# Banded attention products rewritten as paired 64-row half-array matmuls, with PSUM banks, evacuation and phase order reassigned around them

A Trainium2 kernel in raw Bass for eight cores, reviewed for correctness before it was run.

## The reference

~~~python
import numpy as np
import jax
import jax.numpy as jnp
def _softmax(x, axis=-1):
    return jax.nn.softmax(x, axis=axis)
def _gelu(x):
    return jax.nn.gelu(x, approximate=True)
def _silu(x):
    return jax.nn.silu(x)
def _sigmoid(x):
    return jax.nn.sigmoid(x)
def _layernorm(x, axis=-1, eps=1e-5):
    m = jnp.mean(x, axis=axis, keepdims=True)
    v = jnp.var(x, axis=axis, keepdims=True)
    return (x - m) / jnp.sqrt(v + eps)
def _scatter_add(tgt, idx, src, axis=0):
    return tgt.at[idx].add(src)
def _segment_sum(src, seg, n):
    return jax.ops.segment_sum(src, seg, n)
kernel_name = 'mk_prb_d1_jaxref_1024_ac2e21'
def setup_inputs(seed: int = 0):
    np.random.seed(seed)
    _w = jnp.asarray
    def _L0_attn_setup():
        import math
        import jax, jax.numpy as jnp
        import numpy as np
        NUM_HEADS = 8
        ATTN_STD = np.array([1.0, 2.0, 4.0, 8.0, 1.0, 2.0, 4.0, 8.0], dtype=np.float32)
        ATTN_OFFSET = np.array([-1.0, -2.0, -4.0, -8.0, -1.0, -2.0, -4.0, -8.0], dtype=np.float32)
        def _gaussian_attn_weights(qlen, dtype):
            stds = jnp.asarray(ATTN_STD, dtype=dtype)[:, None, None]
            offs = jnp.asarray(ATTN_OFFSET, dtype=dtype)[:, None, None]
            q = jnp.arange(qlen, dtype=dtype)[None, :, None]
            k = jnp.arange(qlen, dtype=dtype)[None, None, :]
            dist = k - q - offs
            inv_norm = 1.0 / (stds * math.sqrt(2.0 * math.pi))
            return inv_norm * jnp.exp(-0.5 * (dist / stds) ** 2)
        key = jax.random.key(seed)
        k1, k2, k3 = jax.random.split(key, 3)
        B, L, D = (2, 2048, 1024)
        values = jax.random.normal(k1, (B, L, D), dtype=jnp.float32)
        input_weights = 0.02 * jax.random.normal(k2, (D, D), dtype=jnp.float32)
        output_weight = 0.02 * jax.random.normal(k3, (D, D), dtype=jnp.float32)
        return {'values': values, 'input_weights': input_weights, 'output_weight': output_weight}
    _L0_attn_in = _L0_attn_setup()
    def _L0_ffn_setup():
        import jax, jax.numpy as jnp
        import numpy as np
        B, S, D = (4, 2048, 1024)
        N_EXPERTS, EXPERT_SIZE = (16, 256)
        WIDTH = N_EXPERTS * EXPERT_SIZE
        key = jax.random.key(seed)
        k_x, k_w1, k_w2, k_g = jax.random.split(key, 4)
        x = jax.random.normal(k_x, (B, S, D), dtype=jnp.float32)
        w1 = jax.random.normal(k_w1, (D, WIDTH), dtype=jnp.float32) / np.sqrt(D).astype(np.float32)
        b1 = jnp.zeros((WIDTH,), dtype=jnp.float32)
        w2 = jax.random.normal(k_w2, (WIDTH, D), dtype=jnp.float32) / np.sqrt(WIDTH).astype(np.float32)
        b2 = jnp.zeros((D,), dtype=jnp.float32)
        return {'x': x, 'w1': w1, 'b1': b1, 'w2': w2, 'b2': b2}
    _L0_ffn_in = _L0_ffn_setup()
    _d = {
        "L0_attn_values": _L0_attn_in["values"],
        "L0_attn_input_weights": _L0_attn_in["input_weights"],
        "L0_attn_output_weight": _L0_attn_in["output_weight"],
        "L0_ffn_w1": _L0_ffn_in["w1"],
        "L0_ffn_b1": _L0_ffn_in["b1"],
        "L0_ffn_w2": _L0_ffn_in["w2"],
        "L0_ffn_b2": _L0_ffn_in["b2"],
    }
    _x0 = _d["L0_attn_values"]
    _d["L0_attn_values"] = jax.random.normal(jax.random.fold_in(jax.random.key(seed), 1), (4, 4096, 1024), dtype=_x0.dtype)
    del _x0
    return _d
def reference(L0_attn_values, L0_attn_input_weights, L0_attn_output_weight, L0_ffn_w1, L0_ffn_b1, L0_ffn_w2, L0_ffn_b2):
    def _L0_attn_ref(values, input_weights, output_weight):
        import math
        import jax, jax.numpy as jnp
        import numpy as np
        NUM_HEADS = 8
        ATTN_STD = np.array([1.0, 2.0, 4.0, 8.0, 1.0, 2.0, 4.0, 8.0], dtype=np.float32)
        ATTN_OFFSET = np.array([-1.0, -2.0, -4.0, -8.0, -1.0, -2.0, -4.0, -8.0], dtype=np.float32)
        def _gaussian_attn_weights(qlen, dtype):
            stds = jnp.asarray(ATTN_STD, dtype=dtype)[:, None, None]
            offs = jnp.asarray(ATTN_OFFSET, dtype=dtype)[:, None, None]
            q = jnp.arange(qlen, dtype=dtype)[None, :, None]
            k = jnp.arange(qlen, dtype=dtype)[None, None, :]
            dist = k - q - offs
            inv_norm = 1.0 / (stds * math.sqrt(2.0 * math.pi))
            return inv_norm * jnp.exp(-0.5 * (dist / stds) ** 2)
        B, L, D = values.shape
        H = NUM_HEADS
        pd = D // H
        v = values @ input_weights.T
        v = v.reshape(B, L, H, pd).transpose(0, 2, 1, 3)
        probs = _gaussian_attn_weights(L, values.dtype)
        attended = jnp.einsum('hqk,bhkd->bhqd', probs, v)
        attended = attended.transpose(0, 2, 1, 3).reshape(B, L, D)
        return attended @ output_weight.T
    def _L0_ffn_ref(x, w1, b1, w2, b2):
        import jax, jax.numpy as jnp
        import numpy as np
        B, S, D = (4, 2048, 1024)
        N_EXPERTS, EXPERT_SIZE = (16, 256)
        WIDTH = N_EXPERTS * EXPERT_SIZE
        h = jax.nn.relu(jnp.einsum('bsd,dw->bsw', x, w1) + b1)
        return jnp.einsum('bsw,wd->bsd', h, w2) + b2
    x = L0_attn_values
    xn = _layernorm(x, axis=-1)
    x = x + _L0_attn_ref(xn, L0_attn_input_weights, L0_attn_output_weight) + _L0_ffn_ref(xn, L0_ffn_w1, L0_ffn_b1, L0_ffn_w2, L0_ffn_b2)
    return x
~~~

## The kernel before

This version passed the check below.

~~~python
import math
import numpy as np
import concourse.bass as bass
import concourse.mybir as mybir
from concourse.bass_utils import run_bass_kernel_spmd
F32 = mybir.dt.float32
BF16 = mybir.dt.bfloat16
AF = mybir.ActivationFunctionType
ALU = mybir.AluOpType
B, S, D, WID, NH = 4, 4096, 1024, 4096, 8
EPS = 1e-5
OWN = 2048
NT = 17
TOK = NT * 128
NO = 16
STD = [1.0, 2.0, 4.0, 8.0]
OFF = [-1.0, -2.0, -4.0, -8.0]
REACH = [16, 30, 62, 124]
PCOL = [128 + 2 * r for r in REACH]
POFF = [sum(PCOL[:k]) for k in range(4)]
GW = PCOL[3]
BASE = 16512
ACC_AT = 0
XN_AT = ACC_AT + 16 * 4096
WIN_AT = XN_AT + 8 * TOK * 2
V_AT = WIN_AT + 16384
ATT_AT = V_AT + NT * 2048
WOUT_AT = ATT_AT + 32768
MISC_AT = WOUT_AT + 16384
NPIECE = 4
PW = WID // NPIECE
PB = PW // 128
VORDER = [(0, 0, 256), (1, 0, 256), (0, 256, 256), (1, 256, 256), (2, 0, 256), (2, 256, 256),
          (0, 512, 256), (1, 512, 256), (2, 512, 256), (3, 0, 256), (3, 256, 256), (3, 512, 256),
          (0, 768, 256), (1, 768, 256), (2, 768, 256), (3, 768, 256)]
XT = 9
NP = 5
NSLOT = 6
VORDER += [(t, gq * 512, 512) for t in range(4, NT) for gq in range(2)]
NF2 = 32 * NPIECE + 1
def out_group(g2):
    if g2 >= NF2 - 2:
        return NO - 1, 512 + 256 * (g2 - (NF2 - 2)), 256
    o, gq = divmod(g2 % 32, 2)
    return o, gq * 512, 512
ROOT_BEHIND = {16: 7, 17: 8, 19: 9, 20: 10, 21: 11, 22: 12, 23: 13, 25: 14, 26: 15, 27: 16}
def groups_of(t):
    return max(i for i, g in enumerate(VORDER) if g[0] <= t) + 1
def build_nc():
    nc = bass.Bass("TRN2", target_bir_lowering=False)
    xp = nc.dram_tensor("xp", [TOK, D], F32, kind="ExternalInput").ap()
    w1 = nc.dram_tensor("w1", [D, WID], F32, kind="ExternalInput").ap()
    w2 = nc.dram_tensor("w2", [WID, D], F32, kind="ExternalInput").ap()
    wint = nc.dram_tensor("wint", [4, 2, 128, 1024], F32, kind="ExternalInput").ap()
    woutt = nc.dram_tensor("woutt", [D, D], F32, kind="ExternalInput").ap()
    small = nc.dram_tensor("small", [128, 36], F32, kind="ExternalInput").ap()
    b2t = nc.dram_tensor("b2t", [128, D], F32, kind="ExternalInput").ap()
    out = nc.dram_tensor("out", [OWN, D], F32, kind="ExternalOutput").ap()
    def at(name, cols, dt, off):
        return nc.alloc_sbuf_tensor_at(name, [128, cols], dt, offset=BASE + off).ap()
    acc = [at(f"acc{i}", 1024, F32, ACC_AT + i * 4096) for i in range(NO)]
    xn = at("xn", 8 * TOK, BF16, XN_AT)
    win_sb = at("win_sb", 8192, BF16, WIN_AT)
    vt = at("vt", NT * 1024, BF16, V_AT)
    att = at("att", 8 * OWN, BF16, ATT_AT)
    wout_sb = at("wout_sb", 8192, BF16, WOUT_AT)
    xntm = [at(f"xntm{i}", 1024, BF16, ATT_AT + (0, 2048, 4096, 6144, 28672, 30720)[i]) for i in range(NSLOT)]
    g0 = at("g0", GW, F32, ATT_AT + 8192)
    psq = [at(f"psq{k}", PCOL[k], F32, ATT_AT + 12288 + k * 1536) for k in range(4)]
    xh = at("xh", 1024, F32, ATT_AT + 24576)
    w1p = [at(f"w1p{i}", 8 * PW, BF16, (WIN_AT, V_AT + 16384)[i]) for i in range(2)]
    w2p = [at(f"w2p{i}", PB * 1024, BF16, (V_AT, ATT_AT + 16384)[i]) for i in range(2)]
    hid = [at(f"hid{i}", PB * 512, BF16, ATT_AT + i * 8192) for i in range(2)]
    b2_sb = at("b2_sb", 1024, F32, MISC_AT)
    prob = at("prob", sum(PCOL), BF16, MISC_AT + 4096)
    id_sb = at("id_sb", 128, BF16, MISC_AT + 6144)
    small_sb = at("small_sb", 36, F32, MISC_AT + 6400)
    one_sb = at("one_sb", 1, F32, MISC_AT + 7680)
    eps_sb = at("eps_sb", 1, F32, MISC_AT + 7744)
    lninv = at("lninv", 4, F32, MISC_AT + 7776)
    pre_sb = at("pre_sb", 1, F32, MISC_AT + 7712)
    st6 = [at(f"st6{i}", 12, F32, MISC_AT + 6592 + i * 64) for i in range(2)]
    mv = at("mv", 2 * NT, F32, MISC_AT + 6720)
    ve = at("ve", NT, F32, MISC_AT + 6880)
    rs = at("rs", NT, F32, MISC_AT + 6976)
    nw = at("nw", NT, F32, MISC_AT + 7072)
    i0 = at("i0", 128, F32, MISC_AT + 7168)
    def xin(t):
        return acc[t] if t < NO else xh
    pb = [nc.alloc_psum_tensor(f"pb{i}", [128, 512], F32).ap() for i in range(8)]
    ptr = [pb[6 + i].bitcast(BF16) for i in range(2)]
    sem = nc.alloc_semaphore
    s_x = [sem(f"s_x{i}") for i in range(NT)]
    s_i0, s_id, s_one, s_small, s_b2 = sem("s_i0"), sem("s_id"), sem("s_one"), sem("s_small"), sem("s_b2")
    s_win = [sem(f"s_win{i}") for i in range(4)]
    s_wout = sem("s_wout")
    s_w1 = [sem(f"s_w1{i}") for i in range(2)]
    s_w2 = [sem(f"s_w2{i}") for i in range(2)]
    s_iota, s_prob, s_step = sem("s_iota"), sem("s_prob"), sem("s_step")
    s_var, s_r0, s_root, s_xn = sem("s_var"), sem("s_r0"), sem("s_root"), sem("s_xn")
    s_xt, s_xfm = sem("s_xt"), sem("s_xfm")
    s_xd = [sem(f"s_xd{t}") for t in range(XT, NT)]
    s_vmm, s_vev = sem("s_vmm"), sem("s_vev")
    s_amm, s_ata, s_atd = sem("s_amm"), sem("s_ata"), sem("s_atd")
    s_omm, s_xb, s_y = sem("s_omm"), sem("s_xb"), sem("s_y")
    s_f1, s_relu, s_f2, s_fin = sem("s_f1"), sem("s_relu"), sem("s_f2"), sem("s_fin")
    s_o = sem("s_o")
    with nc.Block() as block:
        @block.sync
        def _(sync):
            sync.dma_start(xin(0)[:, :], xp[0:128, :]).then_inc(s_x[0], 16)
            sync.wait_ge(s_x[6], 16)
            sync.dma_start(small_sb[:, :], small[:, :]).then_inc(s_small, 16)
            sync.wait_ge(s_x[NT - 1], 16)
            for t in range(XT, NT):
                sync.wait_ge(s_xn, t + 1)
                sync.dma_start_transpose(
                    xn.rearrange("p (c n) -> p c n", c=8)[:, :, t * 128:(t + 1) * 128],
                    xntm[t % NSLOT][:, :]).then_inc(s_xd[t - XT], 16)
            sync.wait_ge(s_wout, 16)
            sync.dma_start(b2_sb[:, :], b2t[:, :]).then_inc(s_b2, 16)
            for g2 in range(32 * (NPIECE - 1), NF2):
                o, col, n = out_group(g2)
                sync.wait_ge(s_fin, g2 + 1)
                sync.dma_start(out[o * 128:(o + 1) * 128, col:col + n],
                               acc[o][:, col:col + n]).then_inc(s_o, 16)
            sync.wait_ge(s_o, 16 * (NF2 - 32 * (NPIECE - 1)))
            sync.nop()
        @block.gpsimd
        def _(g):
            def load_x(t):
                g.dma_start(xin(t)[:, :], xp[t * 128:(t + 1) * 128, :]).then_inc(s_x[t], 16)
            def load_win(q):
                g.dma_start(win_sb.rearrange("p (q h n) -> p q h n", q=4, h=2)[:, q, :, :],
                            wint[q].rearrange("h p n -> p h n")).then_inc(s_win[q], 16)
            load_x(1)
            load_win(0)
            g.iota(i0[:, :], pattern=[[-1, 128]], base=0, channel_multiplier=1,
                   allow_small_or_imprecise_dtypes=True).then_inc(s_i0, 1)
            load_x(2)
            load_win(1)
            load_x(3)
            load_win(2)
            load_x(4)
            load_win(3)
            for t in range(5, NT):
                load_x(t)
            g.iota(g0[:, :], pattern=[[-1, GW]], base=REACH[3], channel_multiplier=1,
                   allow_small_or_imprecise_dtypes=True).then_inc(s_iota, 1)
            def root(t):
                r, q, ve1 = rs[:, t:t + 1], nw[:, t:t + 1], ve[:, t:t + 1]
                g.wait_ge(s_r0, t + 1)
                done = 4 * (t - NP)
                g.tensor_scalar(ve1, mv[:, 2 * t + 1:2 * t + 2], float(np.float32(EPS)), None,
                                op0=ALU.add).then_inc(s_step, 1)
                g.tensor_tensor(q, r, r, op=ALU.mult).then_inc(s_step, 1)
                g.wait_ge(s_step, done + 2)
                g.tensor_tensor(q, q, ve1, op=ALU.mult).then_inc(s_step, 1)
                g.wait_ge(s_step, done + 3)
                g.tensor_scalar(q, q, -0.5, 1.5, op0=ALU.mult, op1=ALU.add).then_inc(s_step, 1)
                g.wait_ge(s_step, done + 4)
                g.tensor_tensor(r, r, q, op=ALU.mult).then_inc(s_root, 1)
            for t in range(NP, NT):
                root(t)
            g.wait_ge(s_xd[NT - 1 - XT], 16)
            g.dma_start(wout_sb.rearrange("p (c n) -> p c n", c=8),
                        woutt.rearrange("(c p) n -> p c n", p=128)).then_inc(s_wout, 16)
            def load_w1(p):
                g.dma_start(
                    w1p[p % 2].rearrange("p (c n) -> p c n", c=8),
                    w1.rearrange("(c p) n -> p c n", p=128)[:, :, p * PW:(p + 1) * PW]
                ).then_inc(s_w1[p % 2], 16)
            def load_w2(p):
                g.dma_start(
                    w2p[p % 2].rearrange("p (c n) -> p c n", c=PB),
                    w2.rearrange("(c p) n -> p c n", p=128)[:, p * PB:(p + 1) * PB, :]
                ).then_inc(s_w2[p % 2], 16)
            g.wait_ge(s_amm, 24)
            load_w1(0)
            g.wait_ge(s_amm, 32)
            load_w2(0)
            g.wait_ge(s_b2, 16)
            for o in range(NO):
                g.wait_ge(s_y, 2 * (o + 1))
                g.tensor_tensor(acc[o][:, :], acc[o][:, :], b2_sb[:, :], op=ALU.add).then_inc(s_xb, 1)
            g.wait_ge(s_omm, 32)
            load_w1(1)
            load_w2(1)
            for p in range(2, NPIECE):
                g.wait_ge(s_f1, 4 * PB * (p - 1))
                load_w1(p)
                g.wait_ge(s_f2, 32 * (p - 1))
                load_w2(p)
        @block.tensor
        def _(pe):
            def transposes(t):
                pe.wait_ge(s_xn, t + 1)
                if t >= 2:
                    pe.wait_ge(s_xfm, t - 1)
                for dc in range(8):
                    mm = pe.transpose(ptr[t % 2][:, dc * 128:(dc + 1) * 128],
                                      xntm[t % NSLOT][:, dc * 128:(dc + 1) * 128], id_sb[:, :])
                mm.then_inc(s_xt, 1)
            def values(i):
                t, col, n = VORDER[i]
                q, nq = col // 256, n // 256
                if t < XT:
                    pe.wait_ge(s_xfm, t + 1)
                else:
                    pe.wait_ge(s_xd[t - XT], 16)
                if t == 0:
                    pe.wait_ge(s_win[q], 16)
                if i >= 4:
                    pe.wait_ge(s_vev, i - 3)
                for dc in range(8):
                    mm = pe.matmul(
                        pb[i % 4][:, 0:n],
                        xn[:, dc * TOK + t * 128:dc * TOK + (t + 1) * 128],
                        win_sb.rearrange("p (q c n) -> p q c n", q=4, c=8)[:, q:q + nq, dc, :],
                        start=(dc == 0), stop=(dc == 7))
                mm.then_inc(s_vmm, 1)
            def attend(c):
                pe.wait_ge(s_vev, groups_of(4 * c + 4))
                if c == 0:
                    pe.wait_ge(s_prob, 4)
                for h in range(NH):
                    a = 8 * c + h
                    k, r = h % 4, REACH[h % 4]
                    if a >= 4:
                        pe.wait_ge(s_ata if a % 2 == 0 else s_atd, a // 2 - 1)
                    tiles = [t for t in range(4 * c - 1, 4 * c + 5) if t >= 0]
                    for t in tiles:
                        left = 128 * t - r
                        lo, hi = max(512 * c, left), min(512 * c + 512, left + PCOL[k])
                        mm = pe.matmul(
                            pb[4 + a % 4][:, lo - 512 * c:hi - 512 * c],
                            vt[:, t * 1024 + h * 128:t * 1024 + (h + 1) * 128],
                            prob[:, POFF[k] + lo - left:POFF[k] + hi - left],
                            start=(t == tiles[0]), stop=(t == tiles[-1]), skip_group_check=True)
                    mm.then_inc(s_amm, 1)
            def project(c):
                pe.wait_ge(s_ata, 4 * (c + 1))
                pe.wait_ge(s_atd, 4 * (c + 1))
                if c == 0:
                    pe.wait_ge(s_wout, 16)
                    pe.wait_ge(s_vev, len(VORDER))
                for og in range(8 * c, 8 * c + 8):
                    o, gq = divmod(og, 2)
                    if og >= 4:
                        pe.wait_ge(s_y, og - 3)
                    for h in range(NH):
                        mm = pe.matmul(
                            pb[og % 4][:, :],
                            att[:, h * OWN + o * 128:h * OWN + (o + 1) * 128],
                            wout_sb[:, h * 1024 + gq * 512:h * 1024 + (gq + 1) * 512],
                            start=(h == 0), stop=(h == 7))
                    mm.then_inc(s_omm, 1)
            def widen(p, c):
                for b in range(PB):
                    g1 = (4 * p + c) * PB + b
                    if g1 == 0:
                        pe.wait_ge(s_ata, 16)
                        pe.wait_ge(s_atd, 16)
                    if g1 >= 4:
                        pe.wait_ge(s_relu, g1 - 3)
                    if c == 0 and b == 0:
                        pe.wait_ge(s_w1[p % 2], 16 * (p // 2 + 1))
                    for dc in range(8):
                        col = dc * PW + b * 128
                        mm = pe.matmul(
                            pb[4 + g1 % 4][:, :], w1p[p % 2][:, col:col + 128],
                            xn[:, dc * TOK + c * 512:dc * TOK + (c + 1) * 512],
                            start=(dc == 0), stop=(dc == 7))
                    mm.then_inc(s_f1, 1)
            def narrow(p, c):
                i = 4 * p + c
                pe.wait_ge(s_relu, PB * (i + 1))
                if c == 0:
                    pe.wait_ge(s_w2[p % 2], 16 * (p // 2 + 1))
                for g2 in range(8 * i, NF2 if i == 4 * NPIECE - 1 else 8 * i + 8):
                    o, col, n = out_group(g2)
                    tt = o % 4
                    if g2 == 0:
                        pe.wait_ge(s_y, 32)
                    if g2 >= 4:
                        pe.wait_ge(s_fin, g2 - 3)
                    for b in range(PB):
                        mm = pe.matmul(
                            pb[g2 % 4][:, 0:n],
                            hid[i % 2][:, b * 512 + tt * 128:b * 512 + (tt + 1) * 128],
                            w2p[p % 2][:, b * 1024 + col:b * 1024 + col + n],
                            start=(b == 0), stop=(b == PB - 1))
                    mm.then_inc(s_f2, 1)
            def warm(n):
                for _ in range(n):
                    pe.matmul(pb[5][:, 0:128], id_sb[:, :], id_sb[:, :], start=True, stop=True)
            pe.wait_ge(s_id, 1)
            warm(44)
            transposes(0)
            warm(36)
            values(0)
            transposes(1)
            warm(14)
            values(1)
            warm(14)
            values(2)
            transposes(2)
            for i in range(3, 7):
                values(i)
            transposes(3)
            for i in range(7, 12):
                values(i)
            transposes(4)
            for i in range(12, 16):
                values(i)
            for t in range(4, NT):
                values(2 * t + 8)
                if t + 1 < XT:
                    transposes(t + 1)
                values(2 * t + 9)
            attend(0)
            attend(1)
            attend(2)
            project(0)
            attend(3)
            project(1)
            project(2)
            project(3)
            widen(0, 0)
            for i in range(4 * NPIECE):
                if i + 1 < 4 * NPIECE:
                    widen(*divmod(i + 1, 4))
                narrow(*divmod(i, 4))
        @block.vector
        def _(v):
            def stats(t):
                v.wait_ge(s_x[t], 16)
                v.bn_stats(st6[t % 2][:, 0:6], xin(t)[:, 0:512])
                v.bn_stats(st6[t % 2][:, 6:12], xin(t)[:, 512:1024])
                v.drain()
                if t >= NP:
                    v.bn_aggr(mv[:, 2 * t:2 * t + 2], st6[t % 2][:, :]).then_inc(s_var, 1)
                    return
                v.bn_aggr(mv[:, 2 * t:2 * t + 2], st6[t % 2][:, :])
                v.drain()
                v.tensor_scalar(ve[:, t:t + 1], mv[:, 2 * t + 1:2 * t + 2], float(np.float32(EPS)),
                                None, op0=ALU.add).then_inc(s_var, 1)
            def normalise(t):
                r, q = rs[:, t:t + 1], nw[:, t:t + 1]
                if t >= NP:
                    v.wait_ge(s_root, t - NP + 1)
                else:
                    v.wait_ge(s_r0, t + 1)
                    v.scalar_tensor_tensor(q, r, ve[:, t:t + 1], r, op0=ALU.mult, op1=ALU.mult)
                    v.drain()
                    v.tensor_scalar(q, q, -0.5, 1.5, op0=ALU.mult, op1=ALU.add)
                    v.drain()
                    v.tensor_mul(r, r, q)
                    v.drain()
                if NSLOT <= t < XT + NSLOT:
                    v.wait_ge(s_xt, t - NSLOT + 1)
                elif t >= XT + NSLOT:
                    v.wait_ge(s_xd[t - NSLOT - XT], 16)
                v.tensor_scalar(xntm[t % NSLOT][:, :], xin(t)[:, :], mv[:, 2 * t:2 * t + 1], r,
                                op0=ALU.subtract, op1=ALU.mult).then_inc(s_xn, 1)
            def att_odd(c):
                for a in range(8 * c + 1, 8 * c + 8, 2):
                    v.wait_ge(s_amm, a + 1)
                    col = (a % 8) * OWN + c * 512
                    v.tensor_copy(att[:, col:col + 512], pb[4 + a % 4][:, :]).then_inc(s_atd, 1)
            def residual(c):
                for og in range(8 * c, 8 * c + 8):
                    o, gq = divmod(og, 2)
                    dst = acc[o][:, gq * 512:(gq + 1) * 512]
                    v.wait_ge(s_omm, og + 1)
                    v.tensor_tensor(dst, pb[og % 4][:, :], dst, op=ALU.add).then_inc(s_y, 1)
            v.memset(eps_sb[:, :], float(np.float32(EPS)))
            for k in range(4):
                v.memset(lninv[:, k:k + 1], -math.log(STD[k] * math.sqrt(2.0 * math.pi)))
            v.memset(one_sb[:, :], 1.0).then_inc(s_one, 1)
            v.wait_ge(s_i0, 1)
            v.tensor_scalar(id_sb[:, :], i0[:, :], 0.0, None, op0=ALU.is_equal).then_inc(s_id, 1)
            for t in range(5):
                stats(t)
                normalise(t)
            stats(5)
            for t in range(5, NT):
                if t + 1 < NT:
                    stats(t + 1)
                normalise(t)
            att_odd(0)
            att_odd(1)
            att_odd(2)
            residual(0)
            att_odd(3)
            residual(1)
            residual(2)
            residual(3)
            for g2 in range(NF2):
                o, col, n = out_group(g2)
                dst = acc[o][:, col:col + n]
                if g2 < 32 and col == 0:
                    v.wait_ge(s_xb, o + 1)
                v.wait_ge(s_f2, g2 + 1)
                v.tensor_tensor(dst, pb[g2 % 4][:, 0:n], dst, op=ALU.add).then_inc(s_fin, 1)
        @block.scalar
        def _(sc):
            def rstd(t):
                r = rs[:, t:t + 1]
                sc.wait_ge(s_var, t + 1)
                if t >= NP:
                    sc.activation(r, mv[:, 2 * t + 1:2 * t + 2], AF.Ln, bias=eps_sb[:, 0:1])
                else:
                    sc.activation(r, ve[:, t:t + 1], AF.Ln)
                sc.drain()
                sc.activation(r, r, AF.Exp, scale=-0.5).then_inc(s_r0, 1)
            def xn_out(t):
                sc.wait_ge(s_xt, t + 1)
                sc.copy(xn.rearrange("p (c n) -> p c n", c=8)[:, :, t * 128:(t + 1) * 128],
                        ptr[t % 2][:, :].rearrange("p (c n) -> p c n", c=8)).then_inc(s_xfm, 1)
            def value_out(i):
                t, col, n = VORDER[i]
                sc.wait_ge(s_vmm, i + 1)
                sc.copy(vt[:, t * 1024 + col:t * 1024 + col + n], pb[i % 4][:, 0:n]).then_inc(s_vev, 1)
            def kernel_row(k):
                lo = REACH[3] - REACH[k]
                if k == 0:
                    sc.wait_ge(s_iota, 1)
                    sc.wait_ge(s_small, 16)
                sc.activation(psq[k][:, :], g0[:, lo:lo + PCOL[k]], AF.Square,
                              bias=one_sb[:, 0:1], scale=small_sb[:, 32 + k:33 + k])
                sc.drain()
                sc.activation(prob[:, POFF[k]:POFF[k] + PCOL[k]], psq[k][:, :], AF.Exp,
                              bias=lninv[:, k:k + 1], scale=-0.5).then_inc(s_prob, 1)
            def att_even(c):
                for a in range(8 * c, 8 * c + 8, 2):
                    sc.wait_ge(s_amm, a + 1)
                    col = (a % 8) * OWN + c * 512
                    sc.copy(att[:, col:col + 512], pb[4 + a % 4][:, :]).then_inc(s_ata, 1)
            sc.wait_ge(s_one, 1)
            sc.activation(pre_sb[:, :], one_sb[:, :], AF.Ln)
            rstd(0)
            xn_out(0)
            rstd(1)
            value_out(0)
            xn_out(1)
            rstd(2)
            value_out(1)
            value_out(2)
            xn_out(2)
            value_out(3)
            rstd(3)
            for i in range(4, 7):
                value_out(i)
            xn_out(3)
            value_out(7)
            rstd(4)
            for i in range(8, 12):
                value_out(i)
            xn_out(4)
            rstd(5)
            value_out(12)
            value_out(13)
            rstd(6)
            value_out(14)
            value_out(15)
            for t in range(4, NT):
                value_out(2 * t + 8)
                if t + 1 < XT:
                    xn_out(t + 1)
                if 2 * t + 8 in ROOT_BEHIND:
                    rstd(ROOT_BEHIND[2 * t + 8])
                value_out(2 * t + 9)
                if 2 * t + 9 in ROOT_BEHIND:
                    rstd(ROOT_BEHIND[2 * t + 9])
                if 10 <= t < 14:
                    kernel_row(t - 10)
            for c in range(4):
                att_even(c)
            sc.wait_ge(s_small, 16)
            for g1 in range(4 * NPIECE * PB):
                i, b = divmod(g1, PB)
                blk = (i // 4) * PB + b
                sc.wait_ge(s_f1, g1 + 1)
                sc.activation(hid[i % 2][:, b * 512:(b + 1) * 512], pb[4 + g1 % 4][:, :], AF.Relu,
                              bias=small_sb[:, blk:blk + 1]).then_inc(s_relu, 1)
    return nc
_NC_CACHE = None
def kernel(L0_attn_values, L0_attn_input_weights, L0_attn_output_weight,
           L0_ffn_w1, L0_ffn_b1, L0_ffn_w2, L0_ffn_b2):
    global _NC_CACHE
    x = np.asarray(L0_attn_values, dtype=np.float32)
    wint = np.asarray(L0_attn_input_weights, dtype=np.float32).T.reshape(2, 4, 128, 4, 256)
    wint = np.ascontiguousarray(wint.transpose(3, 0, 2, 1, 4)).reshape(4, 2, 128, 1024)
    woutt = np.ascontiguousarray(np.asarray(L0_attn_output_weight, dtype=np.float32).T)
    w1 = np.ascontiguousarray(np.asarray(L0_ffn_w1, dtype=np.float32))
    w2 = np.ascontiguousarray(np.asarray(L0_ffn_w2, dtype=np.float32))
    b1 = np.asarray(L0_ffn_b1, dtype=np.float32)
    b2 = np.asarray(L0_ffn_b2, dtype=np.float32)
    b2t = np.ascontiguousarray(np.broadcast_to(b2[None, :], (128, D)))
    if _NC_CACHE is None:
        _NC_CACHE = build_nc()
    nc = _NC_CACHE
    in_maps = []
    for c in range(8):
        b = c // 2
        if c % 2 == 0:
            xp = np.ascontiguousarray(x[b, :TOK])
            sgn = 1.0
        else:
            xp = np.ascontiguousarray(x[b, S - TOK:][::-1])
            sgn = -1.0
        small = np.empty((128, 36), dtype=np.float32)
        small[:, :32] = b1.reshape(32, 128).T
        small[:, 32:] = [sgn / std for std in STD]
        in_maps.append(dict(xp=xp, w1=w1, w2=w2, wint=wint, woutt=woutt,
                            small=small, b2t=b2t))
    res = run_bass_kernel_spmd(nc, in_maps, core_ids=list(range(8)))
    outp = np.empty((B, S, D), dtype=np.float32)
    for c in range(8):
        b = c // 2
        o = res.results[c]["out"]
        if c % 2 == 0:
            outp[b, :OWN] = o
        else:
            outp[b, OWN:] = o[::-1]
    return outp
~~~

## The change

The banded Gaussian product used 128-key tiles on the whole PE array. It now uses 64-key blocks, so that one head's lower-half matmul and another head's upper-half matmul can run side by side on the array's two row halves and fewer columns are streamed. Heads are handled in groups of four that alternate between PSUM banks 4–7 and 0–3. Two semaphores, one per row half, order the swap of halves and the evacuation by ScalarE and VectorE. All attention groups now precede the output projection, and the projection and both feed-forward stages trade their bank sets to fit.

~~~diff
--- before.py
+++ after.py
@@ -1,5 +1,6 @@
 import math
+from itertools import zip_longest
 import numpy as np
 import concourse.bass as bass
 import concourse.mybir as mybir
 from concourse.bass_utils import run_bass_kernel_spmd
@@ -18,8 +19,10 @@
 REACH = [16, 30, 62, 124]
 PCOL = [128 + 2 * r for r in REACH]
 POFF = [sum(PCOL[:k]) for k in range(4)]
 GW = PCOL[3]
+HEADS = [((0, 4), (1, 5)), ((2, 6), (3, 7))]
+BANK_OF = {0: 0, 4: 1, 1: 2, 5: 3, 2: 0, 6: 1, 3: 2, 7: 3}
 BASE = 16512
 ACC_AT = 0
 XN_AT = ACC_AT + 16 * 4096
 WIN_AT = XN_AT + 8 * TOK * 2
@@ -100,9 +103,10 @@
     s_var, s_r0, s_root, s_xn = sem("s_var"), sem("s_r0"), sem("s_root"), sem("s_xn")
     s_xt, s_xfm = sem("s_xt"), sem("s_xfm")
     s_xd = [sem(f"s_xd{t}") for t in range(XT, NT)]
     s_vmm, s_vev = sem("s_vmm"), sem("s_vev")
-    s_amm, s_ata, s_atd = sem("s_amm"), sem("s_ata"), sem("s_atd")
+    s_t0, s_t1 = sem("s_t0"), sem("s_t1")
+    s_ata, s_atd = sem("s_ata"), sem("s_atd")
     s_omm, s_xb, s_y = sem("s_omm"), sem("s_xb"), sem("s_y")
     s_f1, s_relu, s_f2, s_fin = sem("s_f1"), sem("s_relu"), sem("s_f2"), sem("s_fin")
     s_o = sem("s_o")
     with nc.Block() as block:
@@ -174,11 +178,12 @@
                 g.dma_start(
                     w2p[p % 2].rearrange("p (c n) -> p c n", c=PB),
                     w2.rearrange("(c p) n -> p c n", p=128)[:, p * PB:(p + 1) * PB, :]
                 ).then_inc(s_w2[p % 2], 16)
-            g.wait_ge(s_amm, 24)
+            g.wait_ge(s_t0, 32)
+            g.wait_ge(s_t1, 32)
             load_w1(0)
-            g.wait_ge(s_amm, 32)
+            g.wait_ge(s_omm, 8)
             load_w2(0)
             g.wait_ge(s_b2, 16)
             for o in range(NO):
                 g.wait_ge(s_y, 2 * (o + 1))
@@ -218,27 +223,53 @@
                         xn[:, dc * TOK + t * 128:dc * TOK + (t + 1) * 128],
                         win_sb.rearrange("p (q c n) -> p q c n", q=4, c=8)[:, q:q + nq, dc, :],
                         start=(dc == 0), stop=(dc == 7))
                 mm.then_inc(s_vmm, 1)
-            def attend(c):
-                pe.wait_ge(s_vev, groups_of(4 * c + 4))
-                if c == 0:
+            def half_products(g, half, h, first, last):
+                c, k, r = g // 2, h % 4, REACH[h % 4]
+                bank = pb[(4, 0)[g % 2] + BANK_OF[h]]
+                blocks = [j for j in range(max(8 * c - 2, 0), 8 * c + 10)
+                          if j % 2 == half and 64 * j + 64 + r > 512 * c and 64 * j - r < 512 * c + 512]
+                for j in blocks:
+                    t, left, p = j // 2, 64 * j - r, 64 * half
+                    lo, hi = max(512 * c, left), min(512 * c + 512, left + 64 + 2 * r)
+                    off = POFF[k] + lo - (128 * t - r)
+                    yield pe.matmul(
+                        bank[:, lo - 512 * c:hi - 512 * c],
+                        vt[p:p + 64, t * 1024 + h * 128:t * 1024 + (h + 1) * 128],
+                        prob[p:p + 64, off:off + hi - lo],
+                        start=(first and j == blocks[0]), stop=(last and j == blocks[-1]),
+                        skip_group_check=True)
+            def phase(g, h0, h1, first):
+                a, b = half_products(g, 0, h0, first, not first), half_products(g, 1, h1, first, not first)
+                mm0 = mm1 = None
+                for x, y in zip_longest(a, b):
+                    mm0, mm1 = x or mm0, y or mm1
+                mm0.then_inc(s_t0, 1)
+                mm1.then_inc(s_t1, 1)
+            def attend(g):
+                c = g // 2
+                if g % 2 == 0:
+                    pe.wait_ge(s_vev, groups_of(4 * c + 4))
+                if g == 0:
                     pe.wait_ge(s_prob, 4)
-                for h in range(NH):
-                    a = 8 * c + h
-                    k, r = h % 4, REACH[h % 4]
-                    if a >= 4:
-                        pe.wait_ge(s_ata if a % 2 == 0 else s_atd, a // 2 - 1)
-                    tiles = [t for t in range(4 * c - 1, 4 * c + 5) if t >= 0]
-                    for t in tiles:
-                        left = 128 * t - r
-                        lo, hi = max(512 * c, left), min(512 * c + 512, left + PCOL[k])
-                        mm = pe.matmul(
-                            pb[4 + a % 4][:, lo - 512 * c:hi - 512 * c],
-                            vt[:, t * 1024 + h * 128:t * 1024 + (h + 1) * 128],
-                            prob[:, POFF[k] + lo - left:POFF[k] + hi - left],
-                            start=(t == tiles[0]), stop=(t == tiles[-1]), skip_group_check=True)
-                    mm.then_inc(s_amm, 1)
+                if g == 1:
+                    pe.wait_ge(s_vev, len(VORDER))
+                (p, q), (u, w) = HEADS[g % 2]
+                if g >= 2:
+                    pe.wait_ge(s_ata, 2 * (g - 2) + 1)
+                    pe.wait_ge(s_atd, 2 * (g - 2) + 1)
+                phase(g, p, q, True)
+                if g >= 2:
+                    pe.wait_ge(s_ata, 2 * (g - 2) + 2)
+                    pe.wait_ge(s_atd, 2 * (g - 2) + 2)
+                phase(g, u, w, True)
+                pe.wait_ge(s_t0, 4 * g + 1)
+                pe.wait_ge(s_t1, 4 * g + 1)
+                phase(g, q, p, False)
+                pe.wait_ge(s_t0, 4 * g + 2)
+                pe.wait_ge(s_t1, 4 * g + 2)
+                phase(g, w, u, False)
             def project(c):
                 pe.wait_ge(s_ata, 4 * (c + 1))
                 pe.wait_ge(s_atd, 4 * (c + 1))
                 if c == 0:
@@ -249,9 +280,9 @@
                     if og >= 4:
                         pe.wait_ge(s_y, og - 3)
                     for h in range(NH):
                         mm = pe.matmul(
-                            pb[og % 4][:, :],
+                            pb[4 + og % 4][:, :],
                             att[:, h * OWN + o * 128:h * OWN + (o + 1) * 128],
                             wout_sb[:, h * 1024 + gq * 512:h * 1024 + (gq + 1) * 512],
                             start=(h == 0), stop=(h == 7))
                     mm.then_inc(s_omm, 1)
@@ -267,9 +298,9 @@
                         pe.wait_ge(s_w1[p % 2], 16 * (p // 2 + 1))
                     for dc in range(8):
                         col = dc * PW + b * 128
                         mm = pe.matmul(
-                            pb[4 + g1 % 4][:, :], w1p[p % 2][:, col:col + 128],
+                            pb[g1 % 4][:, :], w1p[p % 2][:, col:col + 128],
                             xn[:, dc * TOK + c * 512:dc * TOK + (c + 1) * 512],
                             start=(dc == 0), stop=(dc == 7))
                     mm.then_inc(s_f1, 1)
             def narrow(p, c):
@@ -285,9 +316,9 @@
                     if g2 >= 4:
                         pe.wait_ge(s_fin, g2 - 3)
                     for b in range(PB):
                         mm = pe.matmul(
-                            pb[g2 % 4][:, 0:n],
+                            pb[4 + g2 % 4][:, 0:n],
                             hid[i % 2][:, b * 512 + tt * 128:b * 512 + (tt + 1) * 128],
                             w2p[p % 2][:, b * 1024 + col:b * 1024 + col + n],
                             start=(b == 0), stop=(b == PB - 1))
                     mm.then_inc(s_f2, 1)
@@ -317,16 +348,12 @@
                 values(2 * t + 8)
                 if t + 1 < XT:
                     transposes(t + 1)
                 values(2 * t + 9)
-            attend(0)
-            attend(1)
-            attend(2)
-            project(0)
-            attend(3)
-            project(1)
-            project(2)
-            project(3)
+            for g in range(8):
+                attend(g)
+            for c in range(4):
+                project(c)
             widen(0, 0)
             for i in range(4 * NPIECE):
                 if i + 1 < 4 * NPIECE:
                     widen(*divmod(i + 1, 4))
@@ -362,19 +389,20 @@
                 elif t >= XT + NSLOT:
                     v.wait_ge(s_xd[t - NSLOT - XT], 16)
                 v.tensor_scalar(xntm[t % NSLOT][:, :], xin(t)[:, :], mv[:, 2 * t:2 * t + 1], r,
                                 op0=ALU.subtract, op1=ALU.mult).then_inc(s_xn, 1)
-            def att_odd(c):
-                for a in range(8 * c + 1, 8 * c + 8, 2):
-                    v.wait_ge(s_amm, a + 1)
-                    col = (a % 8) * OWN + c * 512
-                    v.tensor_copy(att[:, col:col + 512], pb[4 + a % 4][:, :]).then_inc(s_atd, 1)
+            def att_second(g):
+                for i, (_, h) in enumerate(HEADS[g % 2]):
+                    v.wait_ge(s_t0, 4 * g + 3 + i)
+                    col = h * OWN + (g // 2) * 512
+                    v.tensor_copy(att[:, col:col + 512],
+                                  pb[(4, 0)[g % 2] + BANK_OF[h]][:, :]).then_inc(s_atd, 1)
             def residual(c):
                 for og in range(8 * c, 8 * c + 8):
                     o, gq = divmod(og, 2)
                     dst = acc[o][:, gq * 512:(gq + 1) * 512]
                     v.wait_ge(s_omm, og + 1)
-                    v.tensor_tensor(dst, pb[og % 4][:, :], dst, op=ALU.add).then_inc(s_y, 1)
+                    v.tensor_tensor(dst, pb[4 + og % 4][:, :], dst, op=ALU.add).then_inc(s_y, 1)
             v.memset(eps_sb[:, :], float(np.float32(EPS)))
             for k in range(4):
                 v.memset(lninv[:, k:k + 1], -math.log(STD[k] * math.sqrt(2.0 * math.pi)))
             v.memset(one_sb[:, :], 1.0).then_inc(s_one, 1)
@@ -387,23 +415,19 @@
             for t in range(5, NT):
                 if t + 1 < NT:
                     stats(t + 1)
                 normalise(t)
-            att_odd(0)
-            att_odd(1)
-            att_odd(2)
-            residual(0)
-            att_odd(3)
-            residual(1)
-            residual(2)
-            residual(3)
+            for g in range(8):
+                att_second(g)
+            for c in range(4):
+                residual(c)
             for g2 in range(NF2):
                 o, col, n = out_group(g2)
                 dst = acc[o][:, col:col + n]
                 if g2 < 32 and col == 0:
                     v.wait_ge(s_xb, o + 1)
                 v.wait_ge(s_f2, g2 + 1)
-                v.tensor_tensor(dst, pb[g2 % 4][:, 0:n], dst, op=ALU.add).then_inc(s_fin, 1)
+                v.tensor_tensor(dst, pb[4 + g2 % 4][:, 0:n], dst, op=ALU.add).then_inc(s_fin, 1)
         @block.scalar
         def _(sc):
             def rstd(t):
                 r = rs[:, t:t + 1]
@@ -431,13 +455,14 @@
                               bias=one_sb[:, 0:1], scale=small_sb[:, 32 + k:33 + k])
                 sc.drain()
                 sc.activation(prob[:, POFF[k]:POFF[k] + PCOL[k]], psq[k][:, :], AF.Exp,
                               bias=lninv[:, k:k + 1], scale=-0.5).then_inc(s_prob, 1)
-            def att_even(c):
-                for a in range(8 * c, 8 * c + 8, 2):
-                    sc.wait_ge(s_amm, a + 1)
-                    col = (a % 8) * OWN + c * 512
-                    sc.copy(att[:, col:col + 512], pb[4 + a % 4][:, :]).then_inc(s_ata, 1)
+            def att_first(g):
+                for i, (h, _) in enumerate(HEADS[g % 2]):
+                    sc.wait_ge(s_t1, 4 * g + 3 + i)
+                    col = h * OWN + (g // 2) * 512
+                    sc.copy(att[:, col:col + 512],
+                            pb[(4, 0)[g % 2] + BANK_OF[h]][:, :]).then_inc(s_ata, 1)
             sc.wait_ge(s_one, 1)
             sc.activation(pre_sb[:, :], one_sb[:, :], AF.Ln)
             rstd(0)
             xn_out(0)
@@ -474,16 +499,16 @@
                 if 2 * t + 9 in ROOT_BEHIND:
                     rstd(ROOT_BEHIND[2 * t + 9])
                 if 10 <= t < 14:
                     kernel_row(t - 10)
-            for c in range(4):
-                att_even(c)
+            for g in range(8):
+                att_first(g)
             sc.wait_ge(s_small, 16)
             for g1 in range(4 * NPIECE * PB):
                 i, b = divmod(g1, PB)
                 blk = (i // 4) * PB + b
                 sc.wait_ge(s_f1, g1 + 1)
-                sc.activation(hid[i % 2][:, b * 512:(b + 1) * 512], pb[4 + g1 % 4][:, :], AF.Relu,
+                sc.activation(hid[i % 2][:, b * 512:(b + 1) * 512], pb[g1 % 4][:, :], AF.Relu,
                               bias=small_sb[:, blk:blk + 1]).then_inc(s_relu, 1)
     return nc
 _NC_CACHE = None
 def kernel(L0_attn_values, L0_attn_input_weights, L0_attn_output_weight,
~~~

## The check

The check is the build for the chip, then a run in the instruction-level simulator with its race detector on. The run must end, and the outputs must be finite and agree with the reference within bounds. The ways it can end:

A. it passes
B. a data race: two accesses to the same memory (SBUF, PSUM or DRAM) that nothing orders, a PSUM bank conflict among them
C. a semaphore race: a wait that different increments can meet, or an increment or clear that is not ordered with a wait and can change what the wait sees
D. deadlock or hang: instructions wait on each other for ever, whether the build finds the cycle, the simulator stops, or the run times out
E. NaN or inf turns up in an output or on the way
F. wrong values: finite, but they differ from the reference by more than the check allows
G. a read of memory that was never written or still holds another tile's data, or an access out of bounds
H. the build refuses the kernel: no space, an operand or instruction that the hardware rules do not allow, or a check of the builder such as low-precision accumulation
I. the chip stops the program with an error

## The review, before the run

**Indices.** For block `j`, the keys are 64j..64j+63 and the queries are `[64j-r, 64j+64+r)`. `off = POFF[k] + lo - (128 * t - r)` spans 0..64+2r for the lower half and 64..128+2r = `PCOL[k]` for the upper, so it stays inside the table. Only r = 124 needs j = 8c-2 and j = 8c+9, and the range contains both. The highest tile is 4c+4, which `groups_of(4 * c + 4)` covers. Weights dropped beyond the reach are about exp(-98) or smaller. Safe.

**Accumulation.** Only the first block of a head's first half has `start`. It clears the bank's written-bits, and later blocks overwrite clear columns or add to set ones. The two halves together cover all 512 columns. Safe.

**Row halves on one bank.** The Trainium skill's PSUM page says that different row tiles may not write one bank at the same time. Phase 1 writes bank p from the lower half and bank q from the upper. The swap in phase 3 follows `wait_ge(s_t0, 4 * g + 1)` and the same wait on `s_t1`. Phase 4 likewise waits for 4g+2. Safe.

**Counts.** Four phases over eight groups give 32 on each of `s_t0` and `s_t1`, matching gpsimd's waits for 32. Head p finishes with the upper half in phase 3 (`s_t1` = 4g+3) and u in phase 4 (4g+4). Heads q and w match on `s_t0`. Each group adds 2 to `s_ata` and 2 to `s_atd`, 16 in all. No wait cycle was found.

**Bank reuse inside attention.** Group g reuses the banks of g-2 after `2 * (g - 2) + 1` and then `+ 2`, which is right. Group 1 takes banks 0–3 after every value group has been evacuated. Banks 6 and 7 were released by the `s_xfm` waits in `values`.

**SBUF overlays.** Head 4 is now written by VectorE over `psq[3]`. `s_prob` → PE → `s_t0` orders that after ScalarE's read. Head 6 over `xh` follows VectorE's own normalisation. `w2p[0]` over `vt` is loaded after both 32-waits. Safe.

**Feed-forward.** `widen` on banks 0–3 waits for `s_ata` and `s_atd` at 16, so group 7 is out. `narrow` on banks 4–7 waits for `s_y` at 32. Safe.

**Projection, the least trusted place.** It moved from `pb[og % 4]` to `pb[4 + og % 4]`. The last user of banks 4–7 is group 6, with heads 0, 4, 1, 5 in banks 4, 5, 6, 7. Their copies are `s_ata` 13 (bank 4), `s_atd` 13 (bank 5), `s_ata` 14 (bank 6) and `s_atd` 14 (bank 7).

The highest values PE has waited for by then come from `attend(7)`: 2·5+1 = 11 and 2·5+2 = 12, which is group 5. `project(0)` then asks only for `4 * (c + 1)` = 4 on each, plus `s_wout` and `s_vev`. The `s_y` guard begins at `og >= 4`.

So og 0..3 write banks 4..7 with no edge from `att_first(6)` or `att_second(6)`. The `s_t0`/`s_t1` waits in `attend(7)` see only PE's own progress. The reads of group 6 follow the PE writes of group 6, but nothing makes the projection's writes follow those reads.

The old waits were enough because projection had banks 0–3, guarded by `s_vev`. The new placement needs at least `s_ata` and `s_atd` at 14 before og 3.

Group 7 lasts longer than two evacuation copies, so the values would probably come out right. That is timing, not order, and a detector that follows semaphores should report ScalarE's read of `pb[4]` against PE's write.

**Build.** Operands start at partitions 0 or 64 with K = 64, both legal row positions, and lhsT and rhs agree.

Chances: A 8%, B 84%, C 1%, D 1%, E 1%, F 2%, G 1%, H 1%, I 1%.

Forecast: B

## The result

The version failed with a data race.

~~~text
PsumBankConflict: PSUM bank conflict (core 0): PE WRITE(pb4) and the earlier Activation READ(pb4) both use PSUM bank 4, partitions 0-31, and nothing orders them: the earlier instruction is Activation instruction #107 and engine PE is only synchronized with Activation instructions through #106. Two engines may not access one 2048-byte PSUM bank within the same 32-partition quadrant at the same time, reads included and whether or not their bytes overlap (here partitions 0-127 on Activation and 0-127 on PE): the bank is one single-ported RAM per partition and the hardware does not arbitrate. On trn2 the NEFF runs to completion and NRT reports TRAINIUM_NC_ERROR_TYPE_PSUM_COLLISION (NRT_EXEC_COMPLETED_WITH_ERR, code 1004), a colliding read can return corrupted data and a colliding Activation or DVE write is mostly dropped; measured for every pairing of a PE write, an Activation read or write and a DVE read or write in one block, clean across quadrants and across banks. Order the two with a semaphore wait, or put them on different banks. (neuron-cc's scheduler fences such pairs, in a pass concourse does not run; Tile serializes the accesses to each PSUM bank.)
Prior Instruction I-4769 : ACT TensorCopy out=[dt.bfloat16@att_62_set+1536:[[16384, 128], [1, 512]]] in=[dt.float32@pb4_set:[[512, 128], [1, 512]]]  update:S[s_ata]++1
Current Instruction I-1384 :  PE Matmult out=[dt.float32@pb4_set:[[512, 128], [1, 512]]] in=[dt.bfloat16@wout_sb_63_set:[[8192, 128], [1, 512]], dt.bfloat16@att_62_set:[[16384, 128], [1, 128]]] start_tensor_calc=True stop_tensor_calc=False tile_size=(128, 128) tile_position=(0, 0) 
~~~

## The repair

A later version passed the same check. Against the failing version:

~~~diff
--- before.py
+++ after.py
@@ -270,8 +270,8 @@
                 pe.wait_ge(s_t1, 4 * g + 2)
                 phase(g, w, u, False)
             def project(c):
-                pe.wait_ge(s_ata, 4 * (c + 1))
-                pe.wait_ge(s_atd, 4 * (c + 1))
+                pe.wait_ge(s_ata, max(4 * (c + 1), 14))
+                pe.wait_ge(s_atd, max(4 * (c + 1), 14))
                 if c == 0:
                     pe.wait_ge(s_wout, 16)
                     pe.wait_ge(s_vev, len(VORDER))
~~~

## Why

The fault lies in the start of the output projection, whose banks moved while its waits stayed the same. `project` now writes `pb[4 + og % 4]`. Its only waits on the evacuation of attention are still `pe.wait_ge(s_ata, 4 * (c + 1))` and the same on `s_atd`. For c = 0 both ask for 4. That covers the `att` columns which `project(0)` reads, but not the banks it overwrites.

The last attention group in banks 4–7 is group 6, since `(4, 0)[g % 2]` gives 4 for even g. Each group raises `s_ata` and `s_atd` by 2. Its four copies are therefore:

- head 0, pb4, ScalarE: `s_ata` = 13
- head 4, pb5, VectorE: `s_atd` = 13
- head 1, pb6, ScalarE: `s_ata` = 14
- head 5, pb7, VectorE: `s_atd` = 14

In PE's code order, `attend(7)` waits for `2 * (g - 2) + 1` = 11 and then `+ 2` = 12. Those are the copies of group 5 in banks 0–3. `project(0)` then asks for 4, which already holds. Its waits on `s_wout` and `s_vev` involve only the weight load and the earlier value copies. The guard `if og >= 4: pe.wait_ge(s_y, og - 3)` does not run for og 0 to 3. The `s_t0` and `s_t1` waits follow PE's own matmuls, not the readers.

The message fits this count. The prior instruction writes `att` at element 1536, which is head 0 with `(g // 2) * 512` = 3·512, so it is the first copy of `att_first(6)`. The current instruction reads `wout_sb` and `att` at offset 0 and writes pb4 with start set, which is og = 0, h = 0. PE is synchronised with Activation through #106 while the read is #107.

If only copies and activations are numbered, from 1, then 94 precede `att_first`. They are 1 preload, 34 in `rstd`, 9 in `xn_out`, 42 in `value_out` and 8 in `kernel_row`. That makes #106 the copy that raises `s_ata` to 12 and #107 the one that raises it to 13. The numbering convention is inferred from this fit.

Before the change, the projection used banks 0–3, whose earlier readers were the value copies. The wait for `len(VORDER)` on `s_vev` ordered those, so 4 on `s_ata` and `s_atd` was enough.

The repair changes both waits to `max(4 * (c + 1), 14)`. At c = 0 PE now stays back until all four copies of group 6 have completed, so og 0 to 3 find their banks released. This is a cure, because real semaphore edges run from each reader to the writer. Both lines are needed: `s_ata` covers pb4 and pb6, and `s_atd` covers pb5 and pb7. For c = 1 and 2 the value 14 has already been met, and for c = 3 the wait is still 16. The wait cannot block for ever, because group 6's copies, and the work ahead of them on ScalarE and VectorE, need nothing that PE issues after `attend(6)`.

The tool named only the pb4 pair. That pb5, pb6 and pb7 lack the same order follows from the code; no run shows the tool reporting them. Nor does any run shown say whether the failing version's numbers would have been right.

## On a chip

It could do harm, depending on timing. The Trainium skill's PSUM page says that a matmul write meeting a ScalarE or VectorE read in one bank and quadrant is not arbitrated, ends with status 1004 and can give the reader wrong data. PE has all of group 7 to issue before it reaches pb4, so the copies may well finish first, but nothing in the code guarantees it and no chip run is shown.

## The review in hindsight

The review forecast B and named the pair that the tool reported: ScalarE's read of `pb[4]` against PE's projection write. The deciding step was to find the last user of the projection's new banks, number its copies (13 and 14 on each semaphore), and set those against the highest values PE had waited for: "2·5+1 = 11 and 2·5+2 = 12, which is group 5". It then noted that `project(0)` asks only for 4 and that the `s_y` guard begins at og 4.

It also refused to count `s_t0` and `s_t1` as proof that the banks had been read, since they "see only PE's own progress". The value it gave as needed, 14 on both semaphores, is what the repair uses. Its remark that the values "would probably come out right" is an estimate that no run shows.

## What to carry to other kernels

When a stage moves to other PSUM banks, find the last reader of each new bank and check that the stage's first writes wait for that reader's increment. A wait that guards the stage's input data need not guard its output banks. Write down the semaphore value that each last copy reaches and compare it with the highest value the writer has waited for. A guard that starts at the fifth group says nothing about the first four, and a semaphore raised by the writer's own engine says nothing about readers on another engine.
